# A change to a kernel

A Trainium2 kernel in Tile for eight cores. Each change is traced through the code before it is run; then its result is given, and at the end why.

## The reference

~~~python
import numpy as np
import jax
import jax.numpy as jnp
def _softmax(x, axis=-1):
    return jax.nn.softmax(x, axis=axis)
def _gelu(x):
    return jax.nn.gelu(x, approximate=True)
def _silu(x):
    return jax.nn.silu(x)
def _sigmoid(x):
    return jax.nn.sigmoid(x)
def _layernorm(x, axis=-1, eps=1e-5):
    m = jnp.mean(x, axis=axis, keepdims=True)
    v = jnp.var(x, axis=axis, keepdims=True)
    return (x - m) / jnp.sqrt(v + eps)
def _scatter_add(tgt, idx, src, axis=0):
    return tgt.at[idx].add(src)
def _segment_sum(src, seg, n):
    return jax.ops.segment_sum(src, seg, n)
kernel_name = 'mk_adj_preln_d2_adj_512_ac8174'
def setup_float32(seed: int = 0):
    np.random.seed(seed)
    _w = jnp.asarray
    def _rec_inputs():
        import jax
        import jax.numpy as jnp
        _gk = jax.random.key(0)
        x = -0.0002928 + 1 * jax.random.normal(jax.random.fold_in(_gk, 1), (3327, 512), jnp.float32)
        _a = jax.random.bernoulli(jax.random.fold_in(_gk, 2), 0.00961827, (3327, 3327))
        _a = jnp.logical_or(_a, jnp.eye(3327, dtype=bool))
        _af = _a.astype(jnp.float32)
        adj = _af
        return x, adj
    x, adj = _rec_inputs()
    def _L0_gnn_setup():
        import jax, jax.numpy as jnp
        import numpy as np
        N = 8192
        F_IN = 512
        F_OUT = 512
        DENSITY = 0.01
        key = jax.random.key(0)
        k_x, k_adj, k_w, k_b = jax.random.split(key, 4)
        input_features = jax.random.normal(k_x, (N, F_IN), dtype=jnp.float32)
        adj = (jax.random.uniform(k_adj, (N, N)) < DENSITY).astype(jnp.float32)
        idx = jnp.arange(N)
        adj = adj.at[idx, idx].set(1.0)
        W = jax.random.normal(k_w, (F_IN, F_OUT), dtype=jnp.float32) / np.sqrt(F_IN)
        b = jax.random.normal(k_b, (F_OUT,), dtype=jnp.float32) * 0.01
        return {'input_features': input_features, 'adj': adj, 'W': W, 'b': b}
    _L0_gnn_all = _L0_gnn_setup()
    _L0_gnn_in = {k: v for k, v in _L0_gnn_all.items() if k in ('W', 'b', )}
    del _L0_gnn_all
    def _L1_gnn_setup():
        import jax, jax.numpy as jnp
        import numpy as np
        N_HEADS = 4
        N_HIDDEN = 512
        SLOPE = 0.01
        NEG = -1000000000.0
        key = jax.random.key(0)
        k1, k2, k3, k4 = jax.random.split(key, 4)
        N, F_IN = (8192, 512)
        h = jax.random.normal(k1, (N, F_IN), dtype=jnp.float32)
        W = jax.random.normal(k2, (F_IN, N_HIDDEN * N_HEADS), dtype=jnp.float32) * 0.05
        a = jax.random.normal(k3, (N_HEADS, 2 * N_HIDDEN, 1), dtype=jnp.float32) * 0.05
        adj_mat = jnp.where(jax.random.uniform(k4, (N, N)) < 0.01, 0.0, NEG).astype(jnp.float32)
        return {'h': h, 'adj_mat': adj_mat, 'W': W, 'a': a}
    _L1_gnn_all = _L1_gnn_setup()
    _L1_gnn_in = {k: v for k, v in _L1_gnn_all.items() if k in ('W', 'a', )}
    del _L1_gnn_all
    return {
        "x": x,
        "adj": adj,
        "L0_gnn_W": _L0_gnn_in["W"],
        "L0_gnn_b": _L0_gnn_in["b"],
        "L1_gnn_W": _L1_gnn_in["W"],
        "L1_gnn_a": _L1_gnn_in["a"],
    }
def reference_float32(x, adj, L0_gnn_W, L0_gnn_b, L1_gnn_W, L1_gnn_a):
    import jax
    import jax.numpy as jnp
    def _L0_gnn_ref(input_features, adj, W, b):
        import jax, jax.numpy as jnp
        import numpy as np
        N = 8192
        F_IN = 512
        F_OUT = 512
        DENSITY = 0.01
        A = (adj != 0).astype(input_features.dtype)
        hidden = input_features @ W + b
        deg = jnp.sum(A, axis=0)
        return A @ hidden / deg[:, None]
    def _L1_gnn_ref(h, adj_mat, W, a):
        import jax, jax.numpy as jnp
        import numpy as np
        N_HEADS = 4
        N_HIDDEN = 512
        SLOPE = 0.01
        NEG = -1000000000.0
        N = h.shape[0]
        ht = (h @ W).reshape(N, N_HEADS, N_HIDDEN).transpose(1, 0, 2)
        a_src = a[:, :N_HIDDEN, 0]
        a_dst = a[:, N_HIDDEN:, 0]
        src = jnp.einsum('hnd,hd->hn', ht, a_src)
        dst = jnp.einsum('hnd,hd->hn', ht, a_dst)
        e = jax.nn.leaky_relu(src[:, :, None] + dst[:, None, :], SLOPE) + adj_mat[None]
        att = jax.nn.softmax(e, axis=-1)
        h_prime = jnp.einsum('hij,hjd->hid', att, ht)
        return h_prime.mean(axis=0)
    h = jnp.maximum(_layernorm(x, axis=-1), 0.0)
    x = x + _L0_gnn_ref(h, adj, L0_gnn_W, L0_gnn_b)
    h = jnp.maximum(_layernorm(x, axis=-1), 0.0)
    x = x + _L1_gnn_ref(h, adj, L1_gnn_W, L1_gnn_a)
    return x
_drawn_inputs = setup_float32
def setup_float32(seed=0):
    import zlib
    import numpy as np
    out = dict(_drawn_inputs(seed))
    spreads = {}
    factors = {'L0_gnn_b': 6.089, 'L1_gnn_a': 5.031}
    for name, (base, spread) in spreads.items():
        noise = np.random.default_rng([zlib.crc32(name.encode()), seed]).standard_normal(out[name].shape)
        drawn = base * np.exp(spread * noise) if base else spread * noise
        out[name] = jnp.asarray(drawn.astype(out[name].dtype))
    for name, factor in factors.items():
        out[name] = (out[name] * factor).astype(out[name].dtype)
    return out
def setup_inputs():
    return {k: jnp.asarray(v).astype(jnp.bfloat16) for k, v in setup_float32(0).items()}
def reference(**inputs):
    out = reference_float32(**{k: v.astype(jnp.float32) for k, v in inputs.items()})
    return jax.tree.map(lambda v: v.astype(jnp.bfloat16), out)
~~~

## The kernel

This version passes the check below.

~~~python
import concourse.bass as bass
import concourse.tile as tile
from concourse import mybir
from concourse.libnrt import (
    PhysicalAddress,
    get_dma_mask_from_physical,
    logical_to_physical_core_id,
)
N = 3327
F = 512
NP = 3328
NT = 26
LI = 416
H = 4
DUP = 3296
FP = mybir.dt.float32
BF = mybir.dt.bfloat16
ALU = mybir.AluOpType
ACT = mybir.ActivationFunctionType
AX = mybir.AxisListType
ET = mybir.EngineType
GROUP = [list(range(8))]
PS = [128, 128, 128, 32]
RCLAMP = 1.1420073898156842e26
EPS = 1e-5
def input_shard_spec():
    return {}
def isl(t):
    return slice(128 * t, 128 * t + PS[t])
def kernel(tc, ins, outs):
    nc = tc.nc
    x, adj = ins["x"], ins["adj"]
    W0, b0 = ins["L0_gnn_W"], ins["L0_gnn_b"]
    W1, a1 = ins["L1_gnn_W"], ins["L1_gnn_a"]
    out = outs[0]
    pid = nc.partition_id()
    lrow = nc.s_assert_within(
        3072 + 32 * pid - (pid + 1) // 8, 3072, 3295,
        skip_runtime_bounds_check_because="pid is in range(8)",
    )
    with (
        tc.sbuf_pool(name="sb", bufs=1) as sb,
        tc.sbuf_pool(name="wk", bufs=2) as wk,
        tc.psum_pool(name="pa", bufs=4) as pa,
        tc.psum_pool(name="pb", bufs=4) as pb,
        tc.manual_schedule(engines={ET.PE, ET.DVE, ET.Activation, ET.Pool, ET.SP}),
    ):
        ident = sb.tile([128, 128], BF, name="ident")
        misc = sb.tile([128, 12, F], BF, name="misc")
        xo, w0, wsl = misc[:, 0:4, :], misc[:, 4:8, :], misc[:, 8:12, :]
        s1 = misc[:].rearrange("p t f -> p (t f)")[:, 0 : 13 * LI].rearrange(
            "p (j i) -> p j i", i=LI
        )
        adjn = sb.tile([128, 4, NP], BF, name="adjn")
        ptb = adjn[:].rearrange("p t n -> p (t n)")[:, 0 : NT * LI].rearrange(
            "p (j i) -> p j i", i=LI
        )
        adjp = sb.tile([128, 4, 256], BF, name="adjp")
        xall = sb.tile([128, NT, F], BF, name="xall")
        b2 = sb.tile([2, F], BF, name="b2")
        w1 = sb.tile([128, 4, 2048], BF, name="w1")
        asl = sb.tile([128, F], BF, name="asl")
        at = sb.tile([128, NT, LI], BF, name="at")
        ea = sb.tile([128, NT, LI], BF, name="ea")
        degp = sb.tile([128, NT], FP, name="degp")
        degm = sb.tile([128, 8, 3], FP, name="degm")
        degl = sb.tile([32, 8], FP, name="degl")
        rdeg = sb.tile([128, 4], FP, name="rdeg")
        h1all = sb.tile([128, NT, F], BF, name="h1all")
        waown = sb.tile([128, 4], FP, name="waown")
        waall = sb.tile([128, 8, 4], FP, name="waall")
        wab = sb.tile([128, 4, 8], BF, name="wab")
        wad = sb.tile([128, 4, 8], BF, name="wad")
        wsb = sb.tile([128, 4, H, 128], BF, name="wsb")
        x1 = sb.tile([128, 4, F], FP, name="x1")
        h1 = sb.tile([128, 4, F], BF, name="h1")
        aggT = sb.tile([128, 4, LI], BF, name="aggT")
        hT = sb.tile([128, 4, LI], BF, name="hT")
        downt = sb.tile([128, 4, H], FP, name="downt")
        dall = sb.tile([128, NT, H], FP, name="dall")
        vv = sb.tile([128, H, NT], FP, name="vv")
        vp = sb.tile([128, H, NT], FP, name="vp")
        rr = sb.tile([128, H, LI], BF, name="rr")
        mask = sb.tile([128, 1], FP, name="mask")
        nhalf = sb.tile([128, 4], FP, name="nhalf")
        ones4 = sb.tile([128, 1], BF, name="ones4")
        ones1 = sb.tile([128, 1], BF, name="ones1")
        outo = sb.tile([128, 4, F], BF, name="outo")
        outl = sb.tile([32, 8, F], BF, name="outl")
        mvx = sb.tile([128, 4, 2], FP, name="mvx")
        rsx = sb.tile([128, 4], FP, name="rsx")
        nmx = sb.tile([128, 4], FP, name="nmx")
        rsa = sb.tile([128, 4, 4], FP, name="rsa")
        hl = sb.tile([128, 4, 2], BF, name="hl")
        hlT = sb.tile([2, LI], BF, name="hlT")
        rsf = sb.tile([128, 4], FP, name="rsf")
        def load_adj(c0, c1):
            c1a = min(c1, DUP)
            nc.sync.dma_start(
                out=adjn[:, 0:3, c0:c1a],
                in_=adj[bass.ds(384 * pid, 384), c0:c1a].rearrange("(t p) c -> p t c", p=128),
            )
            nc.sync.dma_start(out=adjn[0:32, 3, c0:c1a], in_=adj[bass.ds(lrow, 32), c0:c1a])
        nc.sync.dma_start(
            out=xo[:, 0:3, :],
            in_=x[bass.ds(384 * pid, 384), :].rearrange("(t p) f -> p t f", p=128),
        )
        nc.sync.dma_start(out=xo[0:32, 3, :], in_=x[bass.ds(lrow, 32), :])
        load_adj(0, 768)
        load_adj(768, 2048)
        load_adj(2048, NP)
        nc.sync.dma_start(
            out=adjn[:, 0:3, DUP:NP],
            in_=adj[bass.ds(384 * pid, 384), DUP - 1 : N].rearrange("(t p) c -> p t c", p=128),
        )
        nc.sync.dma_start(
            out=adjn[0:32, 3, DUP:NP], in_=adj[bass.ds(lrow, 32), DUP - 1 : N]
        )
        def load_weights():
            nc.gpsimd.dma_start(out=b2[:], in_=b0[:].unsqueeze(0).to_broadcast([2, F]))
            nc.gpsimd.dma_start(out=w0, in_=W0[:, :].rearrange("(k p) f -> p k f", p=128))
            nc.gpsimd.dma_start(
                out=wsl,
                in_=W1[:, bass.ds((pid // 2) * 512, 512)].rearrange("(k p) f -> p k f", p=128),
            )
            af = a1[:, :, :].rearrange("h c o -> (h c o)")
            nc.gpsimd.dma_start(
                out=asl[:], in_=af[bass.ds(pid * 512, 512)].unsqueeze(0).to_broadcast([128, F])
            )
            nc.gpsimd.dma_start(out=w1[:], in_=W1[:, :].rearrange("(k p) f -> p k f", p=128))
        nc.vector.memset(adjn[32:64, 3, :], 0.0)
        nc.vector.memset(adjn[64:128, 3, :], 0.0)
        nc.vector.memset(ident[:], 1.0)
        nc.vector.memset(mask[:], 1.0)
        nc.vector.memset(nhalf[:], -0.5)
        nc.vector.memset(ones4[:], 4.0)
        nc.vector.memset(ones1[:], 1.0)
        nc.vector.memset(rsf[:], 0.0)
        nc.gpsimd.affine_select(
            out=ident[:], in_=ident[:], compare_op=ALU.is_equal, fill=0.0, base=0,
            pattern=[[-1, 128]], channel_multiplier=1,
        )
        nc.gpsimd.affine_select(
            out=mask[:], in_=mask[:], compare_op=ALU.not_equal, fill=0.0, base=-112,
            pattern=[[0, 1]], channel_multiplier=1,
        )
        def adj_T(jp):
            ps = pb.tile([128, 2, LI], BF, name="pt", tag="pb")
            for jj in range(2):
                jt = 2 * jp + jj
                for t in range(4):
                    p = PS[t]
                    if jt < 24:
                        src = adjn[:, t, 128 * jt : 128 * jt + 128]
                    else:
                        src = adjp[:, t, 128 * (jt - 24) : 128 * (jt - 23)]
                    nc.tensor.matmul(
                        ps[:, jj, isl(t)], lhsT=src, rhs=ident[:, :p],
                        is_transpose=True, start=True, stop=True,
                    )
            return ps
        def adj_evac(jp, ps, raw):
            if raw:
                nc.vector.tensor_copy(ea[:, 2 * jp : 2 * jp + 2, :], ps[:])
                src = ea[:, 2 * jp : 2 * jp + 2, :]
            else:
                src = ps
            for jj in range(2):
                jt = 2 * jp + jj
                nc.vector.tensor_scalar(
                    out=at[:, jt, :], in0=src[:, jj, :], scalar1=0.0, scalar2=0.0,
                    op0=ALU.not_equal, op1=ALU.add, accum_out=degp[:, jt : jt + 1],
                )
            if not raw:
                nc.scalar.activation(ea[:, 2 * jp : 2 * jp + 2, :], ps[:], ACT.Exp)
        acc = [None] * 4
        for t in (0, 3, 1, 2):
            acc[t] = pa.tile([128, 4, PS[t]], FP, name="acc", tag="pa")
        def mm(jt, t):
            for k in range(4):
                nc.tensor.matmul(
                    acc[t][:, k, :], lhsT=xall[:, jt, 128 * k : 128 * k + 128],
                    rhs=at[:, jt, isl(t)], start=(jt == 0 and k == 0),
                    stop=(jt == 25 and k == 3), skip_group_check=True,
                )
        nc.vector.memset(mvx[:], 1.0)
        st4 = wk.tile([128, 4, 6], FP, name="st4")
        for t in range(4):
            p = PS[t]
            nc.vector.bn_stats(out=st4[:p, t, :], in_=xo[:p, t, :])
        for t in range(4):
            p = PS[t]
            nc.vector.bn_aggr(out=mvx[:p, t, :], in_=st4[:p, t, :])
        ve4 = wk.tile([128, 4], FP, name="ve4")
        nc.vector.tensor_scalar_add(ve4[:], mvx[:, :, 1], EPS)
        nc.vector.tensor_scalar_mul(nmx[:], mvx[:, :, 0], -1.0)
        nc.gpsimd.tensor_tensor(out=rsx[:], in0=ve4[:], in1=nhalf[:], op=ALU.pow)
        nc.gpsimd.tensor_tensor(out=nmx[:], in0=nmx[:], in1=rsx[:], op=ALU.mult)
        def norm(t):
            p = PS[t]
            nc.scalar.activation(
                h1[:p, t, :], xo[:p, t, :], ACT.Relu,
                bias=nmx[:p, t : t + 1], scale=rsx[:p, t : t + 1],
            )
        collective_outs = [xall[:], h1all[:], waall[:], degm[:], degl[:], dall[:]]
        with tc.collective(replica_groups=GROUP, shared_outs=collective_outs, sems=11) as cc:
            s_wa, s_deg, s_h0, s_h1, s_h2, s_h3, s_d = cc.sems[0:7]
            s_x = cc.sems[7:11]
            def bcast(o, i, sem, **kw):
                return cc.remote_dma_broadcast_einops(o, i, remote_sem=sem, **kw)
            def bcast_rows(big, mine, t, sem):
                if t == 3:
                    inc = 0
                    for u in range(2):
                        inc += bcast(
                            big[:, 24 + u, :], mine[16 * u : 16 * u + 16, 3, :],
                            sem, repeat="R p f -> S (R p) f",
                        )
                    cc.wait_inc(sem, inc, acquire=[big[:, 24:26, :]])
                else:
                    dst = big[:, 0:24, :].rearrange("p (r t) f -> p r t f", r=8)[:, :, t, :]
                    inc = bcast(dst, mine[:, t, :], sem, repeat="R p f -> S p R f")
                    cc.wait_inc(sem, inc, acquire=[dst])
            junk = outo[:].rearrange("p t f -> p (t f)")
            def row_part(n, t):
                c0, c1 = ((0, 768), (768, 2048), (2048, DUP), (DUP + 1, NP))[n]
                nc.vector.tensor_scalar(
                    out=junk[:, 0 : c1 - c0], in0=adjn[:, t, c0:c1], scalar1=0.0,
                    scalar2=0.0, op0=ALU.not_equal, op1=ALU.add,
                    accum_out=rsa[:, t, n : n + 1],
                )
            RAW = (1, 4, 7)
            G0 = [3 * r for r in range(8)]
            JR = [3 * r + 1 for r in range(8)] + [3 * r + 2 for r in range(8)] + [24, 25]
            for jp in range(13):
                ps = adj_T(jp)
                if jp == 11:
                    for jt in G0[:4]:
                        for t in range(4):
                            mm(jt, t)
                adj_evac(jp, ps, jp in RAW)
                if jp == 0:
                    norm(0)
                    bcast_rows(xall, h1, 0, s_x[0])
                    norm(1)
                    bcast_rows(xall, h1, 1, s_x[1])
                if jp == 2:
                    norm(2)
                    norm(3)
                    bcast_rows(xall, h1, 2, s_x[2])
                    bcast_rows(xall, h1, 3, s_x[3])
                    for t in range(4):
                        nc.gpsimd.tensor_copy(
                            adjp[:, t, :].rearrange("p (u r q) -> p u r q", u=2, q=16),
                            adjn[:, t, 3072:3328].rearrange("p (r u q) -> p u r q", u=2, q=16),
                        )
                    load_weights()
            nc.vector.tensor_scalar_mul(at[:, 24, :], at[:, 24, :], mask[:])
            for jp in RAW:
                nc.scalar.activation(
                    ea[:, 2 * jp : 2 * jp + 2, :], ea[:, 2 * jp : 2 * jp + 2, :], ACT.Exp
                )
            inc = bcast(degm[:], degp[:, 0:24], s_deg, rearrange="R p (S t) -> S p R t")
            for u in range(2):
                inc += bcast(
                    degl[16 * u : 16 * u + 16, :].unsqueeze(2),
                    degp[:, 24 + u : 25 + u], s_deg, rearrange="R (S p) c -> S p R c",
                )
            cc.wait_inc(s_deg, inc, acquire=[degm[:], degl[:]])
            for t in range(4):
                for n in range(4):
                    row_part(n, t)
            nc.vector.tensor_scalar_mul(ea[:, 24, :], ea[:, 24, :], mask[:])
            nc.vector.tensor_reduce(out=rsf[:], in_=rsa[:], axis=AX.X, op=ALU.add)
            nc.vector.tensor_copy(hl[:, :, 0], rsf[:])
            nc.vector.tensor_tensor(
                out=hl[:, :, 1], in0=rsf[:], in1=hl[:, :, 0], op=ALU.subtract
            )
            for k in range(4):
                nc.vector.scalar_tensor_tensor(
                    out=outo[:, k, :], in0=wsl[:, k, :], scalar=1.0, in1=asl[:],
                    op0=ALU.mult, op1=ALU.mult, accum_out=waown[:, k : k + 1],
                )
            inc = bcast(waall[:], waown[:], s_wa, repeat="R p f -> S p R f")
            cc.wait_inc(s_wa, inc, acquire=[waall[:]])
            for jt in G0[4:]:
                for t in range(4):
                    mm(jt, t)
            dg = wk.tile([128, 4], FP, name="dg")
            nc.vector.tensor_reduce(
                out=dg[:, 0:3], in_=degm[:].rearrange("p r t -> p t r"), axis=AX.X, op=ALU.add
            )
            nc.vector.tensor_reduce(out=dg[0:32, 3:4], in_=degl[:], axis=AX.X, op=ALU.add)
            nc.vector.reciprocal(rdeg[:, 0:3], dg[:, 0:3])
            nc.vector.reciprocal(rdeg[0:32, 3:4], dg[0:32, 3:4])
            def fin(t, a=0, b=18):
                for jt in JR[a:b]:
                    mm(jt, t)
                if b == 18:
                    nc.scalar.copy(aggT[:, :, isl(t)], acc[t][:, :, :])
            def bias_rows():
                hp = pb.tile([2, LI], BF, name="hp", tag="pb")
                for t in range(4):
                    p = PS[t]
                    nc.tensor.transpose(hp[:, isl(t)], hl[:p, t, :], ident[:p, :p])
                nc.vector.tensor_copy(hlT[:], hp[:])
            lnb = {}
            def lin0_mm(t):
                p = PS[t]
                ps = pb.tile([128, F], FP, name="pw", tag="pb")
                for k in range(4):
                    nc.tensor.matmul(
                        ps[:p], lhsT=aggT[:, k, isl(t)], rhs=w0[:, k, :],
                        start=(k == 0), stop=False,
                    )
                nc.tensor.matmul(ps[:p], lhsT=hlT[:, isl(t)], rhs=b2[:], start=False, stop=True)
                return ps
            def lin0_ln(t, ps):
                p = PS[t]
                nc.vector.scalar_tensor_tensor(
                    out=x1[:p, t, :], in0=ps[:p], scalar=rdeg[:p, t : t + 1],
                    in1=xo[:p, t, :], op0=ALU.mult, op1=ALU.add,
                )
                st = wk.tile([128, 6], FP, name="st")
                mv = wk.tile([128, 2], FP, name="mv")
                ve = wk.tile([128, 1], FP, name="ve1")
                rs = wk.tile([128, 1], FP, name=f"rs1{t}")
                nm = wk.tile([128, 1], FP, name=f"nm1{t}")
                nc.vector.bn_stats(out=st[:p], in_=x1[:p, t, :])
                nc.vector.bn_aggr(out=mv[:p], in_=st[:p])
                nc.vector.tensor_scalar_add(ve[:p], mv[:p, 1:2], EPS)
                nc.gpsimd.tensor_tensor(out=rs[:p], in0=ve[:p], in1=nhalf[:p, 0:1], op=ALU.pow)
                nc.vector.tensor_scalar_mul(nm[:p], mv[:p, 0:1], -1.0)
                nc.gpsimd.tensor_tensor(out=nm[:p], in0=nm[:p], in1=rs[:p], op=ALU.mult)
                lnb[t] = (rs, nm)
            def lin0_out(t):
                p = PS[t]
                rs, nm = lnb[t]
                nc.scalar.activation(
                    h1[:p, t, :], x1[:p, t, :], ACT.Relu, bias=nm[:p], scale=rs[:p]
                )
            def lin0_send(t):
                bcast_rows(h1all, h1, t, [s_h0, s_h1, s_h2, s_h3][t])
            def wa_prep():
                nc.vector.tensor_copy(wab[:], waall[:].rearrange("p r k -> p k r"))
                wdst = waall[:].rearrange("p (h s) k -> p k h s", s=2)
                nc.vector.tensor_copy(wad[:, :, 0:4], wdst[:, :, :, 1])
                wlo = wk.tile([128, 4, 4], FP, name="wlo")
                nc.vector.tensor_tensor(
                    out=wlo[:], in0=wdst[:, :, :, 1], in1=wad[:, :, 0:4], op=ALU.subtract
                )
                nc.vector.tensor_copy(wad[:, :, 4:8], wlo[:])
                for h in range(H):
                    nc.gpsimd.tensor_copy(
                        wsb[:, :, h, :],
                        wab[:, :, 2 * h : 2 * h + 1].to_broadcast([128, 4, 128]),
                    )
            def proj(t):
                p = PS[t]
                ps = pb.tile([128, 4, 128], BF, name="tp", tag="pb")
                for k in range(4):
                    nc.tensor.transpose(
                        ps[:, k, :p], h1[:p, t, 128 * k : 128 * k + 128], ident[:p, :p]
                    )
                nc.scalar.copy(hT[:, :, isl(t)], ps[:, :, :p])
            def proj_d(t):
                p = PS[t]
                dp = pb.tile([128, 8], FP, name="dp", tag="pb")
                for k in range(4):
                    nc.tensor.matmul(
                        dp[:p], lhsT=hT[:, k, isl(t)], rhs=wad[:, k, :],
                        start=(k == 0), stop=(k == 3),
                    )
                dlo = wk.tile([128, 4], FP, name="dlo")
                nc.vector.tensor_copy(dlo[:p], dp[:p, 4:8])
                nc.vector.tensor_tensor(
                    out=downt[:p, t, :], in0=dp[:p, 0:4], in1=dlo[:p], op=ALU.add
                )
            sps = []
            def sproj(h, t):
                for k in range(4):
                    nc.tensor.matmul(
                        sps[h][:, isl(t)], lhsT=wsb[:, k, h, :], rhs=hT[:, k, isl(t)],
                        start=(k == 0), stop=(k == 3),
                    )
            def d_bcast():
                inc = bcast(
                    dall[:, 0:24, :].rearrange("p (r t) h -> p r (t h)", r=8),
                    downt[:, 0:3, :].rearrange("p t h -> p (t h)"),
                    s_d, repeat="R p f -> S p R f",
                )
                for u in range(2):
                    inc += bcast(
                        dall[:, 24 + u, :], downt[16 * u : 16 * u + 16, 3, :],
                        s_d, repeat="R p f -> S (R p) f",
                    )
                cc.wait_inc(s_d, inc, acquire=[dall[:]])
            bias_rows()
            fin(0)
            fin(1, 0, 3)
            ps0 = lin0_mm(0)
            lin0_ln(0, ps0)
            wa_prep()
            fin(1, 3, 18)
            lin0_out(0)
            lin0_send(0)
            fin(3)
            ps1 = lin0_mm(1)
            lin0_ln(1, ps1)
            ps3 = lin0_mm(3)
            lin0_ln(3, ps3)
            proj(0)
            lin0_out(1)
            lin0_send(1)
            sps += [pa.tile([128, LI], FP, name="sp", tag="pa") for _ in range(2)]
            fin(2)
            lin0_out(3)
            lin0_send(3)
            proj(1)
            proj_d(0)
            ps2 = lin0_mm(2)
            lin0_ln(2, ps2)
            proj(3)
            proj_d(1)
            proj_d(3)
            for h in range(2):
                for t in (0, 1, 3):
                    sproj(h, t)
            lin0_out(2)
            sps += [pa.tile([128, LI], FP, name="sp", tag="pa") for _ in range(2)]
            for h in (2, 3):
                for t in (0, 1, 3):
                    sproj(h, t)
            proj(2)
            proj_d(2)
            d_bcast()
            lin0_send(2)
        dm = wk.tile([128, 4], BF, name="dm")
        nc.vector.tensor_reduce(
            out=dm[:], in_=dall[:].rearrange("p t h -> p h t"), axis=AX.X, op=ALU.max
        )
        sproj(0, 2)
        sproj(1, 2)
        dbp = pb.tile([128, H, 128], FP, name="dbp", tag="pb")
        for h in range(H):
            nc.tensor.matmul(
                dbp[:, h, :], lhsT=dm[:, h : h + 1].to_broadcast([128, 128]), rhs=ident[:],
                start=True, stop=True,
            )
        sproj(2, 2)
        sproj(3, 2)
        dmx = wk.tile([128, 4], FP, name="dmx")
        dz = wk.tile([128, 4], FP, name="dz")
        dd = wk.tile([128, H, NT], FP, name="dd")
        def factors(a, b):
            nc.vector.tensor_reduce(out=dmx[:, a:b], in_=dbp[:, a:b, :], axis=AX.X, op=ALU.max)
            nc.vector.tensor_scalar_mul(dz[:, a:b], dmx[:, a:b], 0.99)
            nc.vector.tensor_tensor(
                out=dd[:, a:b, :], in0=dall[:, :, a:b].rearrange("p t h -> p h t"),
                in1=dmx[:, a:b].unsqueeze(2).to_broadcast([128, b - a, NT]), op=ALU.subtract,
            )
            for h in range(a, b):
                nc.scalar.activation(
                    rr[:, h, :], sps[h][:], ACT.Exp, bias=dz[:, h : h + 1], scale=0.99
                )
            nc.scalar.activation(vv[:, a:b, :], dd[:, a:b, :], ACT.Exp)
            nc.scalar.activation(vp[:, a:b, :], dd[:, a:b, :], ACT.Exp, scale=0.01)
        def clamp(h):
            nc.vector.tensor_scalar_min(rr[:, h, :], rr[:, h, :], RCLAMP)
        factors(0, 1)
        clamp(0)
        def p_lin(h, pt, j0):
            for jt in (j0, j0 + 1):
                nc.vector.tensor_scalar(
                    out=pt[:, jt, :], in0=rr[:, h, :], scalar1=vv[:, h, jt : jt + 1],
                    scalar2=vp[:, h, jt : jt + 1], op0=ALU.mult, op1=ALU.max,
                )
        def p_adj(pt, j0):
            nc.vector.tensor_tensor(
                out=pt[:, j0 : j0 + 2, :], in0=pt[:, j0 : j0 + 2, :],
                in1=ea[:, j0 : j0 + 2, :], op=ALU.mult,
            )
        def pgen(h):
            pt = at if h % 2 == 0 else ptb
            p_lin(h, pt, 0)
            for j0 in range(0, NT, 2):
                if j0 + 2 < NT:
                    p_lin(h, pt, j0 + 2)
                p_adj(pt, j0)
            return pt
        def tree(pt):
            nc.vector.tensor_tensor(out=s1, in0=pt[:, 0:13], in1=pt[:, 13:26], op=ALU.add)
            nc.vector.tensor_tensor(
                out=s1[:, 0:6], in0=s1[:, 0:6], in1=s1[:, 6:12], op=ALU.add
            )
            nc.vector.tensor_tensor(
                out=s1[:, 0:3], in0=s1[:, 0:3], in1=s1[:, 3:6], op=ALU.add
            )
        def den():
            dn = pa.tile([128, 4], FP, name="dn", tag="pa")
            rden = wk.tile([128, 4], FP, name="rden")
            for t in range(4):
                p = PS[t]
                for n, kk in enumerate((0, 1, 2, 12)):
                    nc.tensor.matmul(
                        dn[:p, t : t + 1], lhsT=s1[:, kk, isl(t)], rhs=ones4[:],
                        start=(n == 0), stop=(n == 3),
                    )
            nc.vector.reciprocal(rden[:, 0:3], dn[:, 0:3])
            nc.vector.reciprocal(rden[0:32, 3:4], dn[0:32, 3:4])
            return rden
        def wout_mm(h, t, gt):
            p = PS[t]
            ps = pb.tile([128, F], FP, name="po", tag="pb")
            for k in range(4):
                nc.tensor.matmul(
                    ps[:p], lhsT=gt[:, k, isl(t)], rhs=w1[:, k, 512 * h : 512 * h + 512],
                    start=(k == 0), stop=(k == 3),
                )
            return ps
        def wout_add(h, t, ps, rden):
            p = PS[t]
            dst = outo if h == H - 1 else x1
            nc.vector.scalar_tensor_tensor(
                out=dst[:p, t, :], in0=ps[:p], scalar=rden[:p, t : t + 1],
                in1=x1[:p, t, :], op0=ALU.mult, op1=ALU.add,
            )
        def main_ft(pt, k, gt):
            ps = pa.tile([128, LI], FP, name="pg", tag="pa")
            for jt in range(NT):
                nc.tensor.matmul(
                    ps[:], lhsT=h1all[:, jt, 128 * k : 128 * k + 128],
                    rhs=pt[:, jt, :], start=(jt == 0), stop=(jt == NT - 1),
                )
            nc.scalar.copy(gt[:, k, :], ps[:])
        def mm1(ps, pt, jt, k, c0, c1):
            nc.tensor.matmul(
                ps, lhsT=h1all[:, jt, 128 * k : 128 * k + 128], rhs=pt[:, jt, c0:c1],
                start=(jt == JO[0]), stop=(jt == JO[-1]),
            )
        JO = [3 * r + t for t in (0, 1) for r in range(8)] + [24, 25] + [
            3 * r + 2 for r in range(8)
        ]
        JP = [a for r in range(8) for a in (3 * r, 3 * r + 1)] + [24, 25] + [
            3 * r + 2 for r in range(8)
        ]
        def main_jt(h, pt, extra):
            gt = wk.tile([128, 4, LI], BF, name="gt")
            pgs = [pa.tile([128, LI], FP, name="pg", tag="pa") for _ in range(4)]
            for i in range(0, NT, 2):
                a, b = JP[i], JP[i + 1]
                sl = slice(a, b + 1, b - a)
                for jt in (a, b):
                    nc.vector.tensor_scalar(
                        out=pt[:, jt, :], in0=rr[:, h, :], scalar1=vv[:, h, jt : jt + 1],
                        scalar2=vp[:, h, jt : jt + 1], op0=ALU.mult, op1=ALU.max,
                    )
                extra(i)
                nc.vector.tensor_tensor(
                    out=pt[:, sl, :], in0=pt[:, sl, :], in1=ea[:, sl, :], op=ALU.mult
                )
                if i < 20:
                    for jt in (a, b):
                        for k in range(4):
                            nc.tensor.matmul(
                                pgs[k][:], lhsT=h1all[:, jt, 128 * k : 128 * k + 128],
                                rhs=pt[:, jt, :], start=(i == 0 and jt == a), stop=False,
                            )
            for k in range(4):
                for jt in JP[20:]:
                    nc.tensor.matmul(
                        pgs[k][:], lhsT=h1all[:, jt, 128 * k : 128 * k + 128],
                        rhs=pt[:, jt, :], start=False, stop=(jt == JP[-1]),
                    )
                nc.scalar.copy(gt[:, k, :], pgs[k][:])
            return gt
        def ex0(i):
            if i == 2:
                factors(1, 4)
            if i in (6, 8, 10):
                clamp(i // 2 - 2)
        g0 = main_jt(0, at, ex0)
        g1 = main_jt(1, ptb, lambda i: None)
        tree(at)
        p2 = pgen(2)
        rden = den()
        pss = [wout_mm(0, t, g0) for t in range(4)]
        for t in range(4):
            wout_add(0, t, pss[t], rden)
        tree(ptb)
        g2 = wk.tile([128, 4, LI], BF, name="gt")
        for k in range(3):
            main_ft(p2, k, g2)
        p3 = pgen(3)
        rden = den()
        pss = [wout_mm(1, t, g1) for t in range(4)]
        for t in range(4):
            wout_add(1, t, pss[t], rden)
        main_ft(p2, 3, g2)
        tree(p2)
        tree_done = den()
        g3 = wk.tile([128, 4, LI], BF, name="gt")
        def piece(t, a, b):
            ps = pcs[t]
            for k in range(a, b):
                for jt in range(NT):
                    nc.tensor.matmul(
                        ps[:, k, :], lhsT=h1all[:, jt, 128 * k : 128 * k + 128],
                        rhs=p3[:, jt, isl(t)], start=(jt == 0), stop=(jt == NT - 1),
                    )
            if b == 4:
                nc.scalar.copy(g3[:, :, isl(t)], ps[:])
        pcs = {}
        pcs[0] = pa.tile([128, 4, 128], FP, name="pp", tag="pa")
        piece(0, 0, 2)
        for t in range(4):
            ps = wout_mm(2, t, g2)
            wout_add(2, t, ps, tree_done)
        tree(p3)
        piece(0, 2, 4)
        rden = den()
        for t in range(4):
            if t < 3:
                pcs[t + 1] = pa.tile([128, 4, PS[t + 1]], FP, name="pp", tag="pa")
                piece(t + 1, 0, 1 if t < 2 else 4)
            ps = wout_mm(3, t, g3)
            wout_add(3, t, ps, rden)
            if t < 2:
                piece(t + 1, 1, 4)
        with tc.collective(
            replica_groups=GROUP, shared_outs=[xall[:, 0:24, :], outl[:]], sems=4
        ) as cc:
            for arm in tc.SwitchCoreId([ET.Pool, ET.SP]):
                rank = arm.logical % 8
                node = arm.node_id_4
                root_l = arm.logical - rank
                root = logical_to_physical_core_id(root_l, node, trn_type="TRN2")
                if rank == 0:
                    inc = 0
                    for r in range(1, 8):
                        me = logical_to_physical_core_id(root_l + r, node, trn_type="TRN2")
                        inc += bin(get_dma_mask_from_physical(me, root)).count("1")
                    cc.wait_entry_barrier(synchronizes=[xall[:, 0:24, :], outl[:]])
                    o3 = out[0:3072, :].rearrange("(r t p) f -> p r t f", p=128, t=3)
                    for t in range(3):
                        got = xall[:, 8 * t : 8 * t + 8, :]
                        nc.sync.dma_start(out=o3[:, 0, t], in_=outo[:, t, :])
                        cc.wait_inc(cc.sems[t], inc, acquire=[got])
                        nc.sync.dma_start(out=o3[:, 1:8, t], in_=got[:, 1:8, :])
                    nc.sync.dma_start(out=out[3072:3104, :], in_=outo[0:32, 3, :])
                    cc.wait_inc(cc.sems[3], inc, acquire=[outl[:]])
                    nc.sync.dma_start(
                        out=out[3104:3296, :].rearrange("(r p) f -> p r f", p=32),
                        in_=outl[:, 1:7, :],
                    )
                    nc.sync.dma_start(out=out[3296:3327, :], in_=outl[1:32, 7, :])
                else:
                    tgt = PhysicalAddress.from_phys(root, node_id=node)
                    how = dict(
                        pid=tgt.pnc, routing_id=tgt.rid,
                        dma_engine_mask=get_dma_mask_from_physical(arm.pa.phys, root),
                    )
                    for t in range(3):
                        cc.remote_dma(
                            xall[:, 8 * t + rank, :], outo[:, t, :], remote_sem=cc.sems[t], **how
                        )
                    cc.remote_dma(outl[:, rank, :], outo[0:32, 3, :], remote_sem=cc.sems[3], **how)
~~~

## The check

Each version is built for the chip and then run in the instruction-level simulator with its race detector on. The run must end, and the outputs must be finite and agree with the reference within bounds. A version can fail by a data race, a semaphore race, a deadlock, NaN or inf, wrong values, a read of memory that it has not written, or a refusal by the build. The simulator fills memory that was never written with NaN and refuses most reads of bytes that still belong to an earlier tile. Tile gives a tile its slot at its first write; tiles of one tag take their slots in the order in which the code first writes them, while other ready work may be reordered; a deadlock over slots is found when the kernel is built.

## Change 1, to the kernel above

~~~diff
--- before.py
+++ after.py
@@ -90,7 +90,6 @@
         mvx = sb.tile([128, 4, 2], FP, name="mvx")
         rsx = sb.tile([128, 4], FP, name="rsx")
         nmx = sb.tile([128, 4], FP, name="nmx")
-        rsa = sb.tile([128, 4, 4], FP, name="rsa")
         hl = sb.tile([128, 4, 2], BF, name="hl")
         hlT = sb.tile([2, LI], BF, name="hlT")
         rsf = sb.tile([128, 4], FP, name="rsf")
@@ -175,13 +174,24 @@
                 nc.scalar.activation(ea[:, 2 * jp : 2 * jp + 2, :], ps[:], ACT.Exp)
         acc = [None] * 4
         for t in (0, 3, 1, 2):
-            acc[t] = pa.tile([128, 4, PS[t]], FP, name="acc", tag="pa")
+            w = 132 if t == 3 else 512
+            full = pa.tile([128, w], FP, name="acc", tag="pa")
+            acc[t] = full[:, 0 : 4 * PS[t]].rearrange("p (k i) -> p k i", k=4)
+            if t == 3:
+                rsp = full[:, 128:132]
         def mm(jt, t):
             for k in range(4):
                 nc.tensor.matmul(
                     acc[t][:, k, :], lhsT=xall[:, jt, 128 * k : 128 * k + 128],
-                    rhs=at[:, jt, isl(t)], start=(jt == 0 and k == 0),
+                    rhs=at[:, jt, isl(t)], start=(jt == 0 and k == 0 and t != 3),
                     stop=(jt == 25 and k == 3), skip_group_check=True,
+                )
+        def rowsum(jt):
+            for t in range(4):
+                p = PS[t]
+                nc.tensor.matmul(
+                    rsp[:p, t : t + 1], lhsT=at[:, jt, isl(t)], rhs=ones1[:],
+                    start=(jt == 0 and t == 0), stop=(jt == NT - 1), skip_group_check=True,
                 )
         nc.vector.memset(mvx[:], 1.0)
         st4 = wk.tile([128, 4, 6], FP, name="st4")
@@ -221,19 +231,15 @@
                     dst = big[:, 0:24, :].rearrange("p (r t) f -> p r t f", r=8)[:, :, t, :]
                     inc = bcast(dst, mine[:, t, :], sem, repeat="R p f -> S p R f")
                     cc.wait_inc(sem, inc, acquire=[dst])
-            junk = outo[:].rearrange("p t f -> p (t f)")
-            def row_part(n, t):
-                c0, c1 = ((0, 768), (768, 2048), (2048, DUP), (DUP + 1, NP))[n]
-                nc.vector.tensor_scalar(
-                    out=junk[:, 0 : c1 - c0], in0=adjn[:, t, c0:c1], scalar1=0.0,
-                    scalar2=0.0, op0=ALU.not_equal, op1=ALU.add,
-                    accum_out=rsa[:, t, n : n + 1],
-                )
             RAW = (1, 4, 7)
             G0 = [3 * r for r in range(8)]
             JR = [3 * r + 1 for r in range(8)] + [3 * r + 2 for r in range(8)] + [24, 25]
             for jp in range(13):
                 ps = adj_T(jp)
+                if jp in (5, 8, 11):
+                    a, b = {5: (0, 8), 8: (8, 14), 11: (14, 20)}[jp]
+                    for jt in range(a, b):
+                        rowsum(jt)
                 if jp == 11:
                     for jt in G0[:4]:
                         for t in range(4):
@@ -267,11 +273,14 @@
                     degp[:, 24 + u : 25 + u], s_deg, rearrange="R (S p) c -> S p R c",
                 )
             cc.wait_inc(s_deg, inc, acquire=[degm[:], degl[:]])
-            for t in range(4):
-                for n in range(4):
-                    row_part(n, t)
             nc.vector.tensor_scalar_mul(ea[:, 24, :], ea[:, 24, :], mask[:])
-            nc.vector.tensor_reduce(out=rsf[:], in_=rsa[:], axis=AX.X, op=ALU.add)
+            for jt in G0[4:]:
+                for t in range(4):
+                    mm(jt, t)
+            for jt in range(20, NT):
+                rowsum(jt)
+            nc.vector.tensor_copy(rsf[:, 0:3], rsp[:, 0:3])
+            nc.vector.tensor_copy(rsf[0:32, 3:4], rsp[0:32, 3:4])
             nc.vector.tensor_copy(hl[:, :, 0], rsf[:])
             nc.vector.tensor_tensor(
                 out=hl[:, :, 1], in0=rsf[:], in1=hl[:, :, 0], op=ALU.subtract
@@ -283,9 +292,6 @@
                 )
             inc = bcast(waall[:], waown[:], s_wa, repeat="R p f -> S p R f")
             cc.wait_inc(s_wa, inc, acquire=[waall[:]])
-            for jt in G0[4:]:
-                for t in range(4):
-                    mm(jt, t)
             dg = wk.tile([128, 4], FP, name="dg")
             nc.vector.tensor_reduce(
                 out=dg[:, 0:3], in_=degm[:].rearrange("p r t -> p t r"), axis=AX.X, op=ALU.add
@@ -395,8 +401,8 @@
                         s_d, repeat="R p f -> S (R p) f",
                     )
                 cc.wait_inc(s_d, inc, acquire=[dall[:]])
+            fin(0)
             bias_rows()
-            fin(0)
             fin(1, 0, 3)
             ps0 = lin0_mm(0)
             lin0_ln(0, ps0)
@@ -439,16 +445,19 @@
         nc.vector.tensor_reduce(
             out=dm[:], in_=dall[:].rearrange("p t h -> p h t"), axis=AX.X, op=ALU.max
         )
-        sproj(0, 2)
-        sproj(1, 2)
+        for h in range(H):
+            sproj(h, 2)
+        s32 = outo[:].rearrange("p t f -> p (t f)").bitcast(FP)
+        s32b = aggT[:].rearrange("p t f -> p (t f)").bitcast(FP)
+        sv = [sps[0][:], s32[:, 0:LI], s32[:, 512 : 512 + LI], s32b[:, 0:LI]]
+        for h in range(1, H):
+            nc.scalar.copy(sv[h], sps[h][:])
         dbp = pb.tile([128, H, 128], FP, name="dbp", tag="pb")
         for h in range(H):
             nc.tensor.matmul(
                 dbp[:, h, :], lhsT=dm[:, h : h + 1].to_broadcast([128, 128]), rhs=ident[:],
                 start=True, stop=True,
             )
-        sproj(2, 2)
-        sproj(3, 2)
         dmx = wk.tile([128, 4], FP, name="dmx")
         dz = wk.tile([128, 4], FP, name="dz")
         dd = wk.tile([128, H, NT], FP, name="dd")
@@ -461,7 +470,7 @@
             )
             for h in range(a, b):
                 nc.scalar.activation(
-                    rr[:, h, :], sps[h][:], ACT.Exp, bias=dz[:, h : h + 1], scale=0.99
+                    rr[:, h, :], sv[h], ACT.Exp, bias=dz[:, h : h + 1], scale=0.99
                 )
             nc.scalar.activation(vv[:, a:b, :], dd[:, a:b, :], ACT.Exp)
             nc.scalar.activation(vp[:, a:b, :], dd[:, a:b, :], ACT.Exp, scale=0.01)
@@ -480,25 +489,21 @@
                 out=pt[:, j0 : j0 + 2, :], in0=pt[:, j0 : j0 + 2, :],
                 in1=ea[:, j0 : j0 + 2, :], op=ALU.mult,
             )
-        def pgen(h):
+        def pgen(h, extra=lambda j: None):
             pt = at if h % 2 == 0 else ptb
             p_lin(h, pt, 0)
             for j0 in range(0, NT, 2):
                 if j0 + 2 < NT:
                     p_lin(h, pt, j0 + 2)
                 p_adj(pt, j0)
+                extra(j0)
             return pt
-        def tree(pt):
-            nc.vector.tensor_tensor(out=s1, in0=pt[:, 0:13], in1=pt[:, 13:26], op=ALU.add)
-            nc.vector.tensor_tensor(
-                out=s1[:, 0:6], in0=s1[:, 0:6], in1=s1[:, 6:12], op=ALU.add
-            )
-            nc.vector.tensor_tensor(
-                out=s1[:, 0:3], in0=s1[:, 0:3], in1=s1[:, 3:6], op=ALU.add
-            )
-        def den():
-            dn = pa.tile([128, 4], FP, name="dn", tag="pa")
-            rden = wk.tile([128, 4], FP, name="rden")
+        def tree(pt, eng):
+            eng.tensor_tensor(out=s1, in0=pt[:, 0:13], in1=pt[:, 13:26], op=ALU.add)
+            eng.tensor_tensor(out=s1[:, 0:6], in0=s1[:, 0:6], in1=s1[:, 6:12], op=ALU.add)
+            eng.tensor_tensor(out=s1[:, 0:3], in0=s1[:, 0:3], in1=s1[:, 3:6], op=ALU.add)
+        def den_mm(pool, tag):
+            dn = pool.tile([128, 4], FP, name="dn", tag=tag)
             for t in range(4):
                 p = PS[t]
                 for n, kk in enumerate((0, 1, 2, 12)):
@@ -506,6 +511,9 @@
                         dn[:p, t : t + 1], lhsT=s1[:, kk, isl(t)], rhs=ones4[:],
                         start=(n == 0), stop=(n == 3),
                     )
+            return dn
+        def den_inv(dn):
+            rden = wk.tile([128, 4], FP, name="rden")
             nc.vector.reciprocal(rden[:, 0:3], dn[:, 0:3])
             nc.vector.reciprocal(rden[0:32, 3:4], dn[0:32, 3:4])
             return rden
@@ -544,21 +552,33 @@
         JP = [a for r in range(8) for a in (3 * r, 3 * r + 1)] + [24, 25] + [
             3 * r + 2 for r in range(8)
         ]
-        def main_jt(h, pt, extra):
+        def main_jt(h, pt, extra, extra_pe=lambda i: None):
             gt = wk.tile([128, 4, LI], BF, name="gt")
             pgs = [pa.tile([128, LI], FP, name="pg", tag="pa") for _ in range(4)]
+            def lin(i):
+                for jt in JP[i : i + 2]:
+                    nc.vector.tensor_scalar(
+                        out=pt[:, jt, :], in0=rr[:, h, :], scalar1=vv[:, h, jt : jt + 1],
+                        scalar2=vp[:, h, jt : jt + 1], op0=ALU.mult, op1=ALU.max,
+                    )
+            lin(0)
             for i in range(0, NT, 2):
                 a, b = JP[i], JP[i + 1]
                 sl = slice(a, b + 1, b - a)
-                for jt in (a, b):
-                    nc.vector.tensor_scalar(
-                        out=pt[:, jt, :], in0=rr[:, h, :], scalar1=vv[:, h, jt : jt + 1],
-                        scalar2=vp[:, h, jt : jt + 1], op0=ALU.mult, op1=ALU.max,
+                if i == 0:
+                    for jt in (a, b):
+                        nc.vector.tensor_tensor(
+                            out=pt[:, jt, :], in0=pt[:, jt, :], in1=ea[:, jt, :], op=ALU.mult
+                        )
+                    lin(2)
+                else:
+                    if i + 2 < NT:
+                        lin(i + 2)
+                    nc.vector.tensor_tensor(
+                        out=pt[:, sl, :], in0=pt[:, sl, :], in1=ea[:, sl, :], op=ALU.mult
                     )
                 extra(i)
-                nc.vector.tensor_tensor(
-                    out=pt[:, sl, :], in0=pt[:, sl, :], in1=ea[:, sl, :], op=ALU.mult
-                )
+                extra_pe(i)
                 if i < 20:
                     for jt in (a, b):
                         for k in range(4):
@@ -575,30 +595,37 @@
                 nc.scalar.copy(gt[:, k, :], pgs[k][:])
             return gt
         def ex0(i):
-            if i == 2:
+            if i == 10:
                 factors(1, 4)
-            if i in (6, 8, 10):
-                clamp(i // 2 - 2)
+            if i in (16, 18, 20):
+                clamp(i // 2 - 7)
+        dns = {}
+        def pe1(i):
+            if i == 18:
+                dns[0] = den_mm(pb, "pb")
         g0 = main_jt(0, at, ex0)
-        g1 = main_jt(1, ptb, lambda i: None)
-        tree(at)
+        tree(at, nc.gpsimd)
+        g1 = main_jt(1, ptb, lambda i: None, pe1)
         p2 = pgen(2)
-        rden = den()
+        tree(ptb, nc.gpsimd)
+        rden = den_inv(dns[0])
         pss = [wout_mm(0, t, g0) for t in range(4)]
-        for t in range(4):
-            wout_add(0, t, pss[t], rden)
-        tree(ptb)
+        def adds0(j):
+            if j == 8:
+                for t in range(4):
+                    wout_add(0, t, pss[t], rden)
         g2 = wk.tile([128, 4, LI], BF, name="gt")
-        for k in range(3):
-            main_ft(p2, k, g2)
-        p3 = pgen(3)
-        rden = den()
+        main_ft(p2, 0, g2)
+        p3 = pgen(3, adds0)
+        main_ft(p2, 1, g2)
+        dn1 = den_mm(pa, "pa")
+        tree(p2, nc.gpsimd)
+        rden = den_inv(dn1)
         pss = [wout_mm(1, t, g1) for t in range(4)]
         for t in range(4):
             wout_add(1, t, pss[t], rden)
+        main_ft(p2, 2, g2)
         main_ft(p2, 3, g2)
-        tree(p2)
-        tree_done = den()
         g3 = wk.tile([128, 4, LI], BF, name="gt")
         def piece(t, a, b):
             ps = pcs[t]
@@ -613,19 +640,20 @@
         pcs = {}
         pcs[0] = pa.tile([128, 4, 128], FP, name="pp", tag="pa")
         piece(0, 0, 2)
+        rden = den_inv(den_mm(pa, "pa"))
+        tree(p3, nc.vector)
         for t in range(4):
             ps = wout_mm(2, t, g2)
-            wout_add(2, t, ps, tree_done)
-        tree(p3)
+            wout_add(2, t, ps, rden)
         piece(0, 2, 4)
-        rden = den()
+        rden = den_inv(den_mm(pa, "pa"))
         for t in range(4):
             if t < 3:
                 pcs[t + 1] = pa.tile([128, 4, PS[t + 1]], FP, name="pp", tag="pa")
-                piece(t + 1, 0, 1 if t < 2 else 4)
+                piece(t + 1, 0, 1)
             ps = wout_mm(3, t, g3)
             wout_add(3, t, ps, rden)
-            if t < 2:
+            if t < 3:
                 piece(t + 1, 1, 4)
         with tc.collective(
             replica_groups=GROUP, shared_outs=[xall[:, 0:24, :], outl[:]], sems=4
~~~

### Trace

1. Hunks in order.
 - `rsa` is removed.
 - The `acc` tiles become `full` [128,512], or [128,132] for t=3 with `rsp = full[:, 128:132]` in the same PSUM bank. `mm` loses its start for t=3, and `rowsum` is new.
 - `row_part` and `junk` go. `rowsum` runs at jp 5, 8, 11 and after the loop.
 - `rsf` is copied from `rsp`, and the `G0[4:]` matmuls move up.
 - `fin(0)` precedes `bias_rows`.
 - `sproj(h,2)` is gathered. Three `sps` tiles are copied to fp32 views of `outo` and `aggT`.
 - `tree` takes an engine, and `den` splits into `den_mm` and `den_inv` (tags pa or pb).
 - `main_jt` pipelines `lin`, and `factors(1,4)` moves to i=10.
 - The tail for heads 1 to 3 is reordered, and `piece(3)` is split.

2. Does the missing start leave acc[3] on stale data? The first PE write to that bank is `rowsum(0)`, t=0, with `start=(jt == 0 and t == 0 ...)`, M=128, at jp 5. The PSUM page of the Trainium skill says such a matmul clears the bits of the whole bank in the quadrants written, here all four. It sets only column 128. Then t=1 and t=2 overwrite columns 129 and 130, and t=3 (p=32) overwrites column 131 in quadrant 0. `mm(0,3)` at jp 11 finds columns 0..127 clear and overwrites. Later trips accumulate. No further start touches the bank, because `mm` excludes t=3. TensorE writes land in issue order by the same page. The shared bank therefore sums correctly.

3. Is `at` ready for each rowsum? jp 5 reads jt 0..7, written by `adj_evac` 0..3. jp 8 reads 8..13 (evac 4..6). jp 11 reads 14..19 (evac 7..9). The last loop reads 20..25 after evac 12. All writers come earlier in the code, so the PE has no wait on later DVE work.

4. Are the row sums the same numbers? The old parts skipped position 3296. That is 3072 + 224: r=7, u=0, q=0, so partition 112 of jt 24. `at[:, 24, :]` is multiplied by `mask` (zero at 112) before `rowsum(24)`. The values are 0 or 1 and the sums are fp32, hence exact. `rsf[:, 0:3]` reads columns written on 128 partitions, and `rsf[0:32, 3:4]` reads the 32 written. The remainder of `rsf` holds its memset zero. `ones1` is memset to 1.0 early on.

5. Can the DVE copies of `rsp` meet PE writes to that bank? Before the copies come `mm(...,3)` for `G0[4:]` and the rowsums; after them `fin(3)` writes it again. Same-bank accesses of two engines within one tensor are serialized by the framework, and `acc[3]` and `rsp` are views of one `full`. In between, `fin(0)` uses another bank. The collision is closed by that tracking.

6. Do the moved `G0[4:]` matmuls wait in a cycle? They need only `xall` t=0 rows (`s_x[0]`), already needed at jp 11. Every core sends those after jp 0. The DVE then waits for the PE before `waown`, and the `s_wa` broadcast follows; nothing before it waits on `s_wa`. `bias_rows` after `fin(0)` still precedes `lin0_mm(0)`, which reads `hlT`.

7. pa slots: the first writes become acc[3], acc[0], acc[1], acc[2], four tiles for four slots. The first `sps` write follows `fin(2)`, by which time every acc has its `scalar.copy`. The widths 512 and 132 fp32 fit one bank.

8. Are the `sv` views sound? `outo` is 2048 bf16 = 1024 fp32; columns 0..415 and 512..927 fit and do not overlap. `aggT` is 1664 bf16 = 832 fp32; 0..415 fit. The last reader of `aggT` is `lin0_mm(2)`, earlier. `outo` last held the throwaway product for `waown`, and its final values are written by `wout_add(3,...)`, long after `factors(1,4)` reads `sv`. The ACT copies follow all four `sproj(h,2)`, and each is fp32 to fp32. Starts are 4-byte multiples.

9. Does moving `factors` to i=10 starve anything? `main_jt(0)` needs four pa slots: three are freed by the ACT copies, the fourth by the `factors(0,1)` activation on `sps[0]`. `dbp` stays in pb with no other pb tile before i=18 of head 1. `clamp(i // 2 - 7)` gives 1, 2, 3 at 16, 18, 20. All precede `main_jt(1)`.

10. `main_jt` by hand: `lin(0)` does jt 0, 1; i=0 multiplies both, then `lin(2)` does 3, 4. At i=2, `lin(4)` does 6, 7, then 3, 4 are multiplied. At i=18 the slice is 2:6:3, giving 2 and 5, lined at i=16. At i=24 no lin is issued and 20, 23 are multiplied. Matmuls cover JP[0..19], then JP[20..25]. Each tile is scaled once and multiplied once.

11. Is `s1` overwritten too early? The sequence is tree(at) on Pool, `den_mm` at i=18 of head 1, tree(ptb), `dn1`, tree(p2), a den on pa, tree(p3) on DVE, and the last den. Each tree is emitted after the preceding den's matmuls, so tracking gives Pool or DVE a wait on PE. Pool operands are SBUF bf16, and no PSUM operand reaches it. The in-place adds map element to same element. The bf16 result is summed from rows 0, 1, 2, 12 as the fold leaves them. The GPSIMD page warns only about data crossing cores; each partition stays on its own core here.

12. Is `at` or `ptb` refilled while Pool reads it? `pgen(2)` writes `at` after tree(at) in the code, and `pgen(3)` writes `ptb` after tree(ptb). Both are write-after-read pairs on the same tiles, so DVE waits for Pool. tree(ptb) itself waits for `den_mm`, which waits for tree(at); no edge returns to `pgen`.

13. pb slots at the tail: dns[0] plus four `po` exceed four by one, so one `wout_mm(0)` waits for `den_inv(dns[0])`, issued on DVE before it. The four `po` are then held until j=8 of `pgen(3)`. Meanwhile PE uses pa for `main_ft(p2,0)`, `main_ft(p2,1)` and `dn1`. DVE reaches j=8 without later PE work. `wout_mm(1)` follows. No cycle forms.

14. The names `rden` and `pss` inside `adds0` resolve when called, during `pgen(3)`, before reassignment, so head 0 values are used. `gt` has two slots: g2's first write waits for `wout_mm(0)`, g3's for `wout_mm(1)`, both earlier on PE.

15. The last loop: `piece(1,1,4)`, `piece(2,1,4)` and `piece(3,1,4)` end trips 0, 1, 2, so g3's slice t is copied before `wout_mm(3,t)`. Starts between k columns clear bits over finished columns only.

16. Weighing: no fault followed to an end. The riskiest new access is `mm(0,3)` without a start in the bank it shares with `rsp`; it is closed by `start=(jt == 0 and t == 0 ...)` in `rowsum`, issued first at jp 5. The `s1` handovers across Pool, PE and DVE come next, closed by code order. The forecast is a pass.

Verdict before the run: it passes the check (chance of passing: 88 in 100).

### Result

The version passed the check.

## Why change 1 passed

A near version gave wrong values:

~~~text
AssertionError: relative error 1.805451e+04 > 2e-2
assert 18054.507112649404 < 0.02
~~~

From that version to this one:

~~~diff
--- before.py
+++ after.py
@@ -446,6 +446,11 @@
             out=dm[:], in_=dall[:].rearrange("p t h -> p h t"), axis=AX.X, op=ALU.max
         )
-        sproj(0, 2)
-        sproj(1, 2)
+        for h in range(H):
+            sproj(h, 2)
+        s32 = outo[:].rearrange("p t f -> p (t f)").bitcast(FP)
+        s32b = aggT[:].rearrange("p t f -> p (t f)").bitcast(FP)
+        sv = [sps[0][:], s32[:, 0:LI], s32[:, 512 : 512 + LI], s32b[:, 0:LI]]
+        for h in range(1, H):
+            nc.scalar.copy(sv[h], sps[h][:])
         dbp = pb.tile([128, H, 128], FP, name="dbp", tag="pb")
         for h in range(H):
@@ -454,6 +459,4 @@
                 start=True, stop=True,
             )
-        sproj(2, 2)
-        sproj(3, 2)
         dmx = wk.tile([128, 4], FP, name="dmx")
         dz = wk.tile([128, 4], FP, name="dz")
@@ -468,5 +471,5 @@
             for h in range(a, b):
                 nc.scalar.activation(
-                    rr[:, h, :], sps[h][:], ACT.Exp, bias=dz[:, h : h + 1], scale=0.99
+                    rr[:, h, :], sv[h], ACT.Exp, bias=dz[:, h : h + 1], scale=0.99
                 )
             nc.scalar.activation(vv[:, a:b, :], dd[:, a:b, :], ACT.Exp)
@@ -615,7 +618,8 @@
         main_ft(p2, 0, g2)
         p3 = pgen(3, adds0)
+        main_ft(p2, 1, g2)
+        dn1 = den_mm(pa, "pa")
         tree(p2, nc.gpsimd)
-        main_ft(p2, 1, g2)
-        rden = den_inv(den_mm(pa, "pa"))
+        rden = den_inv(dn1)
         pss = [wout_mm(1, t, g1) for t in range(4)]
         for t in range(4):
~~~

The riskiest thread is the one buffer `s1`, which carries every head's denominator sums. `tree(pt, eng)` overwrites it and `den_mm` reads it. Tracking follows code order, so a den placed after the wrong tree is fully ordered and reads the wrong head. That rule comes from the code, with the order tracking described for the framework.

The version keeps each tree, den pair intact: `tree(at)` then `dns[0]` at i=18, `tree(ptb)` then `dn1 = den_mm(pa, "pa")`, and only then `tree(p2, nc.gpsimd)`.

The near version had `tree(p2, nc.gpsimd)` first and `den_inv(den_mm(pa, "pa"))` after it. Head 1's sums were gone, and `wout_add(1, t, ...)` scaled head 1 by head 2's reciprocals. Those sums carry each head's own `rr`, an exponential, so they can differ by orders of magnitude. The finite error 1.805451e+04 fits; no run isolates this line.

The `sv` copies in the other hunks free `pa` slots early. Without them `pgs[1]` to `pgs[3]` wait for `factors(1, 4)` at i=10. The vector work up to there needs no matmul of `main_jt(0)`, so this is a delay, not a wrong value.

The bank shared by `rsp` and `acc[3]` is kept right by `start=(jt == 0 and t == 0)` in `rowsum`, issued first, and by `t != 3` in the start of `mm`.

On a chip. No chip run of this version is shown, and a pass in the simulator leaves that open.

The trace in hindsight. The forecast was right. Step 11 decided it: it lists tree(ptb), `dn1`, tree(p2) in that order and says each tree comes after the preceding den's matmuls, which is exactly what the near version broke. Step 16 ranked the `rsp` bank above `s1`, while the only failure shown lies at `s1`.

Recounted and confirmed: position 3296 is partition 112 of jt 24; rowsum ranges 0..7, 8..13, 14..19 and 20..25 follow evacs 0..3, 4..6, 7..9 and 12; JP[18], JP[19] are 2 and 5; five `pb` tiles meet four slots.

The pass settles, in the build and the simulator, the doubts over slots, the missing start and the Pool trees. No step rested on left-out lines.

To carry over. When a change moves a reduction to another engine or earlier in the code, and its scratch buffer is shared by several heads, list every writer and reader of that buffer in code order and check that each reader still follows its own head's writer; order tracking prevents a race, not a swapped value.
